# A change to a kernel

A Trainium2 kernel in raw Bass for eight cores. Each change is traced through the code before it is run; then its result is given, and at the end why.

## The inputs

The reference program's inputs, by name, type and shape, before any split over the cores:

~~~text
x: float32 [16, 256, 128]
ctx_1024: float32 [16, 64, 128]
mask_BxS2_bf0: bool [16, 64]
mask_BxS2_bk0: bool [16, 64]
g_xattn: float32 [2]
g_ffn: float32 [2]
L0_xattn_Wq: float32 [128, 128]
L0_xattn_bq: float32 [128]
L0_xattn_Wk: float32 [128, 128]
L0_xattn_bk: float32 [128]
L0_xattn_Wv: float32 [128, 128]
L0_xattn_bv: float32 [128]
L0_xattn_Wo: float32 [128, 128]
L0_xattn_bo: float32 [128]
L0_ffn_router_w: float32 [128, 4]
L0_ffn_router_b: float32 [4]
L0_ffn_w1: float32 [4, 128, 512]
L0_ffn_w3: float32 [4, 128, 512]
L0_ffn_w2: float32 [4, 512, 128]
L1_xattn_ln_x_w: float32 [128]
L1_xattn_ln_x_b: float32 [128]
L1_xattn_ln_l_w: float32 [128]
L1_xattn_ln_l_b: float32 [128]
L1_xattn_Wq: float32 [128, 512]
L1_xattn_Wkv: float32 [128, 1024]
L1_xattn_q_scale: float32 [64]
L1_xattn_k_scale: float32 [64]
L1_xattn_Wo: float32 [512, 128]
L1_xattn_ln_o_w: float32 [128]
L1_xattn_ln_o_b: float32 [128]
L1_ffn_Wg: float32 [8, 128]
L1_ffn_routing_bias: float32 [8]
L1_ffn_W1: float32 [8, 341, 128]
L1_ffn_W2: float32 [8, 341, 128]
L1_ffn_W3: float32 [8, 128, 341]
L1_ffn_Ws1: float32 [341, 128]
L1_ffn_Ws2: float32 [341, 128]
L1_ffn_Ws3: float32 [128, 341]
~~~

## The kernel

This version passes the check below. Parts that the changes do not touch are left out, as marked.

~~~python
from contextlib import ExitStack
import concourse.bass as bass
import numpy as np
from concourse import mybir
F32 = mybir.dt.float32
F32R = mybir.dt.float32r
I32 = mybir.dt.int32
U8 = mybir.dt.uint8
ACT = mybir.ActivationFunctionType
ALU = mybir.AluOpType
AX = mybir.AxisListType
P = 128
NCORES = 8
NB, NT, NCTX = 16 // NCORES, 256, 64
TOK, CTX = NB * NT, NB * NCTX
TILES = TOK // P
H0, C0 = 16, 8
H1, C1 = 8, 64
INNER = H1 * C1
KEYS = NT + NCTX
F0, F1 = 512, 341
# ... lines 22 to 31 stand in the diff
    _n += _w
NROWS = _n
# ... lines 34 to 36 left out
        self.gates = experts
# ... lines 38 to 42 left out
        self.units = -(-self.hidden // P)
# ... lines 44 to 62 left out
    def at(self, u):
        return u * 3 * P
    def unit_cols(self, u):
        return 2 * self.width[u] + P
# ... lines 67 to 72 left out
L0 = Layer("f0", E0, F0, E0, K0, 2)
L1 = Layer("f1", E1 + 1, F1, E1, K1, 3)
SEL_AT = {L0.name: 0, L1.name: len(L0.patterns) * P}
SEL_COLS = (len(L0.patterns) + len(L1.patterns)) * P
SEL_ROWS = P
WA_COLS = 3 * INNER
def pieces(cols, step):
    return [(at, min(step, cols - at)) for at in range(0, cols, step)]
def by_units(L, n):
# ... lines 82 to 88 stand in the diff
    cos = np.repeat(np.cos(t), 2, axis=1)
    sin = np.repeat(np.sin(t), 2, axis=1)
    sin[:, ::2] *= -1.0
    cos, sin = (np.tile(a, (1, H0)).T.astype(np.float32) for a in (cos, sin))
    scale = np.float32(C0 ** -0.5)
    rope = np.concatenate([cos[:, :NCTX], sin[:, :NCTX], cos[:, QPOS:] * scale, sin[:, QPOS:] * scale], 1)
# ... lines 95 to 101 stand in the diff
    for L in (L0, L1):
# ... lines 103 to 112 stand in the diff
    f = lambda *parts: np.ascontiguousarray(np.concatenate(parts, 1))
    wq, wk = a["L0_xattn_Wq"], a["L0_xattn_Wk"]
    both = lambda v: np.tile(v, P // C1)
    colv = {"bq": a["L0_xattn_bq"], "bq_swap": a["L0_xattn_bq"][swap], "bk": a["L0_xattn_bk"],
# ... lines 117 to 123 stand in the diff
    cat9 = lambda shared, w: np.concatenate([shared[None], w])
    def ffn(L, up, gate, down):
        e, h = (np.array(v) for v in zip(*L.order))
        rows = np.zeros((L.units * P, P), np.float32)
        rows[:L.hidden] = down[e, h]
        ups, gates = up[e, :, h].T, gate[e, :, h].T
        return f(*(part for u in range(L.units) for part in (
            ups[:, u * P:u * P + L.width[u]], gates[:, u * P:u * P + L.width[u]], rows[u * P:(u + 1) * P])))
    n1 = lambda n: cat9(a[f"L1_ffn_Ws{n}"], a[f"L1_ffn_W{n}"]).transpose(0, 2, 1)
    return {
        "x": a["x"].reshape(TOK, P),
        "ctxT": np.ascontiguousarray(a["ctx_1024"].reshape(CTX, P).T),
        "ctx": np.ascontiguousarray(a["ctx_1024"].reshape(CTX, P)),
        "wA": f(wq, wq[:, swap], wk, wk[:, swap], a["L0_xattn_Wv"], a["L0_xattn_Wo"]).reshape(P, 6, P),
# ... lines 138 to 143 stand in the diff
        "wo1": np.ascontiguousarray(a["L1_xattn_Wo"].reshape(4, P, P).transpose(1, 0, 2)),
        "w0": ffn(L0, a["L0_ffn_w1"], a["L0_ffn_w3"], a["L0_ffn_w2"]),
# ... lines 146 to 148 left out
def build(nc, ins, out):
    ctx = ExitStack()
    ds = bass.ds
    with ctx:
        def sb(name, shape, dt=F32, scope=ctx):
            return scope.enter_context(nc.sbuf_tensor(name, shape, dt))
        def sem(name):
            return ctx.enter_context(nc.semaphore(name))
        x = sb("x_res", [P, TILES, P])
        eye = sb("eye", [P, P])
        cst = sb("cst", [P, NCST])
        sel = sb("sel", [SEL_ROWS, SEL_COLS], F32R)
        rows = sb("rows", [P, NROWS])
# ... lines 162 to 173 stand in the diff
        g2 = sb("g2", [P, TILES, P], F32R)
        def split_weights(name, n, scope):
# ... lines 176 to 179 left out
        wa_raw, wa_lo, wa_hi = split_weights("wa", WA_COLS, ctx)
        w1_raw, w1_lo, w1_hi = split_weights("w1", L1.cols, ctx)
        scope_b = ExitStack()
        xs_hi, xs_lo = (sb(n, [P, TOK], F32R, scope=scope_b) for n in ("xs_hi", "xs_lo"))
# ... lines 184 to 192 left out
        w0_raw, w0_lo, w0_hi = split_weights("w0", L0.cols, scope_b)
        scope_b.close()
        scope_a = ExitStack()
        ctxr = sb("ctxr", [P, P], scope=scope_a)
        ctx_stat, ctx_mv = sb("ctx_stat", [P, 6], scope=scope_a), sb("ctx_mv", [P, 2], scope=scope_a)
        ctx32, ctxT = sb("ctx32", [P, CTX], scope=scope_a), sb("ctxT", [P, CTX], scope=scope_a)
        wA = sb("wA", [P, 6, P], scope=scope_a)
        krope, ktmp = sb("krope", [P, CTX], scope=scope_a), sb("ktmp", [P, CTX], scope=scope_a)
        mneg = sb("mneg", [P, NCTX], scope=scope_a)
# ... lines 202 to 218 stand in the diff
        key_row = sb("key_row", [P, NB, KEYS], scope=scope_c)
# ... lines 220 to 236 left out
        bank = [ctx.enter_context(nc.psum_tensor(f"bank{i}", [P, 512], F32)) for i in range(8)]
        def C(name):
            a, b = CST[name]
            return cst[:, a:b]
        def col(name):
            k = COLS.index(name)
            return cols[:, k:k + 1]
        def row(name):
            a, b = ROW_AT[name]
# ... lines 246 to 264 stand in the diff
        c_setup, c_xn, c_t, c_lat32, c_hi, c_lo, c_proj, c_qk, c_sq, c_ss, c_v, c_rq, c_kcn, c_kn, c_turned, c_tq, c_tk = (
            sem(n) for n in (
                "c_setup", "c_rows", "c_rows_turned", "c_lat32", "c_kv_hi", "c_kv_lo", "c_projected", "c_qk_read",
                "c_squares", "c_sums", "c_values_read", "c_norms", "c_ctx_keys_normed", "c_keys_normed", "c_qk_turned", "c_qT", "c_kT"))
        c_s, c_sm, c_nb, c_exp, c_rd, c_pn, c_pt, c_p0, c_p1, c_p2, c_pv, c_o, c_y, c_yd, c_x = (sem(n) for n in (
            "c_scores", "c_masked", "c_bias", "c_exp", "c_sum_reciprocals", "c_p_normed", "c_p_turned", "c_pT0",
            "c_pT1", "c_pT2", "c_pv", "c_oT", "c_y", "c_y_read", "c_x"))
        class FfnSems:
            def __init__(self, L):
                self.rows, self.turned, self.x_hi, self.x_lo, self.logits, self.shifted, self.gate_exp, self.gates, \
                    self.gates_turned, self.gT, self.up, self.silu, self.h, self.gated, self.hi, self.lo, self.down, \
                    self.spread, self.y_read, self.y_turned, self.x = (sem(f"{L.name}_{n}") for n in (
# ... lines 277 to 279 left out
        S_OF = {L0.name: FfnSems(L0), L1.name: FfnSems(L1)}
# ... lines 281 to 289 left out
        WORK = START + RAMP + [w for both in BESIDE_SLOT.values() for part in both for w in part] + END
# ... lines 291 to 313 left out
        def _(sp):
# ... lines 315 to 328 stand in the diff
            for n, (at, width) in enumerate(W1_PIECES):
                sp.dma_start(w1_raw[:, at:at + width], ins["w1"][:, at:at + width]).then_inc(w1_loaded[n], 16)
            rows_out = out.rearrange("(t p) d -> p t d", p=P)
            for b in range(NB):
# ... lines 333 to 339 stand in the diff
                return pool.tensor_tensor(lo[:, at:at + width], raw[:, at:at + width],
                                          hi[:, at:at + width].bitcast(F32), ALU.subtract)
            def w1_lo_part(u):
                pool.wait_ge(w1_hi_made, u + 1)
                lo_part(w1_raw, w1_hi, w1_lo, L1.at(u), L1.unit_cols(u)).then_inc(w1_lo_made, 1)
            def h_low(L, u):
                S, w = S_OF[L.name], L.width[u]
                if u >= HS_BUFS:
                    pool.wait_ge(S.down, u - HS_BUFS + 1)
                pool.wait_ge(S.hi, u + 1)
                pool.tensor_tensor(h_lo[0:w, u % HS_BUFS, :], h32[0:w, u % H_BUFS, :],
                                   h_hi[0:w, u % HS_BUFS, :].bitcast(F32), ALU.subtract).then_inc(S.lo, 1)
            def p_normed(m, t):
                pool.wait_ge(c_rd, 2 * m + t + 1)
                for it in (2 * t, 2 * t + 1):
# ... lines 355 to 372 stand in the diff
            pool.tensor_tensor(keys, keys, rqb[:, 1, 0:H1].unsqueeze(2).to_broadcast([P, H1, C1]), ALU.mult)\
                .then_inc(c_kcn, 1)
            for m in range(SLOTS):
                for t in range(2):
                    p_normed(m, t)
                for u in rest[m * len(rest) // SLOTS:(m + 1) * len(rest) // SLOTS]:
                    w1_lo_part(u)
            for u in range(L1.units):
# ... lines 381 to 447 stand in the diff
                    mm.then_inc(c_kvc, 1)
            def ffn(L, w_hi, w_lo, split_done):
                S, G = S_OF[L.name], L.gates
                def logits():
                    pe.wait_ge(S.x_lo, 1)
                    r0 = 0 if L is L0 else 2 * E0
# ... lines 454 to 477 left out
                def down(u):
                    w, at = L.width[u], L.at(u) + 2 * L.width[u]
                    pe.wait_ge(S.hi, u + 1)
                    for q, (wt, ht) in enumerate(((w_hi, h_hi), (w_lo, h_hi), (w_hi, h_lo))):
                        if q == 2:
                            pe.wait_ge(S.lo, u + 1)
# ... lines 484 to 489 stand in the diff
                mm.then_inc(S.turned, 1)
                pe.wait_ge(S.x_hi, 1)
                for u in range(L.units):
                    up(u)
                    if u == GATES_IN:
                        pe.wait_ge(S.gates, 1)
# ... lines 496 to 593 left out
            def pass_c():
# ... lines 595 to 619 left out
                    c_values(m)
# ... lines 621 to 632 stand in the diff
            keep_clock_up(4)
            ffn(L1, w1_hi, w1_lo, lambda u: pe.wait_ge(w1_lo_made, u + 1))
        @block.scalar
# ... lines 636 to 680 stand in the diff
                act.activation(sq[:, 1, :], bank[1][:, :], ACT.Square).then_inc(c_csq, 1)
                act.wait_ge(c_kvc, 2)
                act.copy(vc32[:, :], bank[2][:, :]).then_inc(c_vc, 1)
            def ffn(L):
                S, E, G = S_OF[L.name], L.E, L.gates
# ... lines 686 to 691 left out
                def h_high(u):
# ... lines 693 to 697 left out
                        act.wait_ge(S.down, u - HS_BUFS + 1)
# ... lines 699 to 704 stand in the diff
                    silu(u)
                    if u == GATES_IN:
                        act.wait_ge(S.gates_turned, 1)
                        act.copy(gT[:, :], bank[X_BANK][:, :]).then_inc(S.gT, 1)
# ... lines 709 to 720 left out
                act.wait_ge(S.down, L.units)
                act.copy(acc[:, :], bank[Y_BANK][:, :]).then_inc(S.y_read, 1)
# ... lines 723 to 810 left out
        def _(dve):
            done = [0]
            def link(ins_):
                done[0] += 1
                ins_.then_inc(own, 1)
                dve.wait_ge(own, done[0])
            def rsqrt(v, n, mul=1.0, add=LN_EPS, least=None, buf=rs, at=0):
                a, y, s = (buf[:, k, at:at + n] for k in range(3))
                if least is None:
                    link(dve.tensor_scalar(a, v, mul, add, ALU.mult, ALU.add))
                else:
                    link(dve.tensor_scalar(a, v, least, None, ALU.max))
                link(dve.tensor_scalar(y.bitcast(I32), a.bitcast(I32), -0.5, float(MAGIC), ALU.mult, ALU.add))
                f = 3.0 / 8.0
                link(dve.tensor_tensor(s, y, y, ALU.mult))
                link(dve.tensor_tensor(s, s, a, ALU.mult))
                link(dve.scalar_tensor_tensor(out=s, in0=s, scalar=-10.0 / 3.0, in1=s, op0=ALU.add, op1=ALU.mult))
                link(dve.scalar_tensor_tensor(out=y, in0=s, scalar=5.0, in1=y, op0=ALU.add, op1=ALU.mult))
                link(dve.scalar_tensor_tensor(out=s, in0=y, scalar=-0.5 * f ** 3, in1=y, op0=ALU.mult, op1=ALU.mult))
                link(dve.tensor_tensor(s, s, a, ALU.mult))
                link(dve.scalar_tensor_tensor(out=y, in0=s, scalar=1.5 * f, in1=y, op0=ALU.add, op1=ALU.mult))
                return y
            def tile(t):
                return x[:, t, :]
# ... lines 835 to 841 left out
            def rows_in(tiles, mul=1.0, add=LN_EPS):
                some = range(TILES)[tiles]
                r = rsqrt(mv[:, tiles, 1], len(some), mul, add)
                for i, t in enumerate(some):
                    ins_ = dve.tensor_scalar(xn[:, t, :], tile(t), mv[:, t, 0:1], r[:, i:i + 1], ALU.subtract, ALU.mult)
# ... lines 847 to 856 stand in the diff
                for t in (1, 3):
                    dve.bn_stats(stat[:, t, :], tile(t))
                dve.wait_ge(ctx_loaded, 16)
                link(dve.bn_stats(stat[:, 2, :], ctxr[:, :]))
                for t in (1, 2, 3):
                    ins_ = dve.bn_aggr(mv[:, t, :], stat[:, t, :])
                link(ins_)
                r = rsqrt(mv[:, 1:4, 1], 3, at=1, buf=rs)
                for b in range(NB):
# ... lines 866 to 939 stand in the diff
                def route():
# ... lines 941 to 943 left out
                    bias, tri = ("router_b", "tri0") if L is L0 else ("routing_bias", "tri1")
# ... lines 945 to 968 left out
                    dve.tensor_tensor(g2[:, :, G:2 * G], ghot[:, :, 0:G], g2[:, :, 0:G].bitcast(F32), ALU.subtract)\
                       .then_inc(S.gates, 1)
                def hidden(u):
# ... lines 972 to 982 left out
                    ins_.then_inc(S.h, 1)
                def gate(u):
# ... lines 985 to 987 left out
                    h = h32[0:w, u % H_BUFS, :]
# ... lines 989 to 995 stand in the diff
                route()
# ... lines 997 to 1002 left out
                for b in range(NB):
                    xs = x[:, 2 * b:2 * b + 2, :]
                    y = bank[X_BANK][:, b * NT:(b + 1) * NT].rearrange("p (t d) -> p t d", t=2)
                    dve.tensor_tensor(xs, y, xs, ALU.add).then_inc(S.x, 1)
# ... lines 1007 to 1143 left out
    ins = {k: nc.dram_tensor(f"in_{k}", a.shape, mybir.dt.from_np(a.dtype), kind="ExternalInput").ap()
           for k, a in arrays[0].items()}
# ... lines 1146 to 1149 left out
~~~

## The check

Each version is built for the chip and then run in the instruction-level simulator with its race detector on. The run must end, and the outputs must be finite and agree with the reference within bounds. A version can fail by a data race, a semaphore race, a deadlock, NaN or inf, wrong values, a read of memory that it has not written, or a refusal by the build. The simulator fills memory that was never written with NaN and refuses most reads of bytes that still belong to an earlier tile.

## Change 1, to the kernel above

~~~diff
--- before.py
+++ after.py
@@ -22,10 +22,11 @@
 E0, K0, E1, K1 = 4, 2, 8, 4
 QPOS = NT - NCTX
 NEG = -float(np.finfo(np.float32).max)
+BARRED = -2.0 ** 100
 LN_EPS = 1e-5
 MAGIC = 0x5F3759DF
 COLS = ["bq", "bq_swap", "bk", "bk_swap", "bv", "ln_l_w", "ln_l_b", "ln_x_w", "ln_x_b", "q_scale", "k_scale"]
-ROWS = {"bo": P, "bv": P, "router_b": E0, "routing_bias": E1, "ln_o_w": P, "ln_o_b": P, "g": 4}
+ROWS = {"router_b": E0, "routing_bias": E1, "ln_o_w": P, "ln_o_b": P, "g": 4}
 ROW_AT, _n = {}, 0
 for _k, _w in ROWS.items():
     ROW_AT[_k] = (_n, _n + _w)
@@ -82,7 +83,7 @@
     return [(L.at(u), sum(L.unit_cols(v) for v in range(u, min(u + n, L.units)))) for u in range(0, L.units, n)]
 W0_UNITS, W1_UNITS = 2, 3
 W0_PIECES, WA_PIECES, W1_PIECES = by_units(L0, W0_UNITS), pieces(WA_COLS, WA_COLS // 2), by_units(L1, W1_UNITS)
-W1_IN_L0 = 8
+W0_EARLY, W0_NEXT, W1_IN_L0 = 10, 2, 5
 def constants():
     inv = (1.0 / np.float32(10000.0) ** (np.arange(0, C0, 2, dtype=np.float32) / C0)).astype(np.float32)
     t = np.arange(NT, dtype=np.float32)[:, None] * inv[None, :]
@@ -95,7 +96,7 @@
     eye = np.eye(P, dtype=np.float32)
     p = np.arange(P)
     head_of = (p[:, None] // C0 % 4 == np.arange(4)[None, :]).astype(np.float32)
-    vhalf = (p[:, None] // 64 == np.arange(16)[None, :] // C0).astype(np.float32)
+    vsel = (p[:, None] // 64 + 2 * (np.arange(64)[None, :] // 32) == np.arange(64)[None, :] % 32 // C0).astype(np.float32)
     barred = (np.arange(NCTX)[None, :] > p[:, None] % 64).astype(np.float32)
     tri0, tri1 = (np.tile(np.tril(np.ones((n, n), np.float32), -1).reshape(1, n * n), (P, 1)) for n in (E0, E1))
     sel = np.zeros((SEL_ROWS, SEL_COLS), np.float32)
@@ -103,10 +104,10 @@
         for n, owners in enumerate(L.patterns):
             for i, e in enumerate(owners):
                 sel[[e, L.gates + e], SEL_AT[L.name] + n * P + i] = 1.0
-    return {"eye": eye, "cst": np.ascontiguousarray(np.concatenate([rope, head_of, vhalf, barred, tri0, tri1], 1)
+    return {"eye": eye, "cst": np.ascontiguousarray(np.concatenate([rope, head_of, vsel, barred, tri0, tri1], 1)
                                                     .astype(np.float32)), "sel": sel}
 CST = {"cos_k": (0, 64), "sin_k": (64, 128), "cos_q": (128, 192), "sin_q": (192, 256),
-       "head_of": (256, 260), "vhalf": (260, 276), "barred": (276, 340), "tri0": (340, 356), "tri1": (356, 420)}
+       "head_of": (256, 260), "vsel": (260, 324), "barred": (324, 388), "tri0": (388, 404), "tri1": (404, 468)}
 NCST = CST["tri1"][1]
 def lay_out(a):
     swap = np.arange(P) ^ 1
@@ -117,7 +118,7 @@
             "bk_swap": a["L0_xattn_bk"][swap], "bv": a["L0_xattn_bv"], "ln_l_w": a["L1_xattn_ln_l_w"],
             "ln_l_b": a["L1_xattn_ln_l_b"], "ln_x_w": a["L1_xattn_ln_x_w"], "ln_x_b": a["L1_xattn_ln_x_b"],
             "q_scale": both(a["L1_xattn_q_scale"]), "k_scale": both(a["L1_xattn_k_scale"])}
-    rowv = {"bo": a["L0_xattn_bo"], "bv": a["L0_xattn_bv"], "router_b": a["L0_ffn_router_b"],
+    rowv = {"router_b": a["L0_ffn_router_b"],
             "routing_bias": a["L1_ffn_routing_bias"], "ln_o_w": a["L1_xattn_ln_o_w"], "ln_o_b": a["L1_xattn_ln_o_b"],
             "g": np.concatenate([a["g_xattn"], a["g_ffn"]])}
     pad, keep = a["mask_BxS2_bf0"], a["mask_BxS2_bk0"]
@@ -138,6 +139,7 @@
         **constants(),
         "rows": np.ascontiguousarray(np.broadcast_to(np.concatenate([rowv[k] for k in ROWS])[None], (P, NROWS))),
         "cols": np.ascontiguousarray(np.stack([colv[k] for k in COLS], 1)),
+        "line": np.concatenate([a["L0_xattn_bo"], a["L0_xattn_bv"], np.ones(P, np.float32)])[None].astype(np.float32),
         "pad": np.ascontiguousarray(np.repeat(pad.reshape(NB, 1, NCTX), 64, 1).reshape(P, NCTX)),
         "kmask": np.ascontiguousarray(np.broadcast_to(keep[None], (P, NB, NCTX))),
         "rw": f(a["L0_ffn_router_w"], a["L1_ffn_Wg"].T),
@@ -162,12 +164,13 @@
         cols = sb("cols", [P, len(COLS)])
         rw = sb("rw", [P, E0 + E1])
         rw_r = sb("rw_r", [P, 2 * (E0 + E1)], F32R)
+        line = sb("line", [1, 3 * P])
         pad = sb("pad", [P, NCTX], U8)
         kmask = sb("kmask", [P, NB, NCTX], U8)
         wo1 = sb("wo1", [P, 4, P])
         tg = sb("tg", [P, 4])
         stat, mv = sb("stat", [P, TILES, 6]), sb("mv", [P, TILES, 2])
-        rs = sb("rs", [P, 3, TILES])
+        rs, nmr = sb("rs", [P, 3, TILES]), sb("nmr", [P, TILES])
         xn = sb("xn", [P, TILES, P])
         ctx_hi, ctx_lo = (sb(n, [P, CTX], F32R) for n in ("ctx_hi", "ctx_lo"))
         warm = sb("warm", [P, 1])
@@ -202,17 +205,14 @@
         mctx, omT = sb("mctx", [P, NB], scope=scope_a), sb("omT", [P, NB], scope=scope_a)
         xqT = sb("xqT", [P, NB, NCTX], scope=scope_a)
         qr1, qr2, qT = (sb(n, [P, NB, NCTX], scope=scope_a) for n in ("qr1", "qr2", "qT"))
-        ctxdup = sb("ctxdup", [P, NB, 2, NCTX], scope=scope_a)
-        vtmp = sb("vtmp", [P, NB * P], scope=scope_a)
-        vbd = sb("vbd", [P, NB, 8, 16], scope=scope_a)
+        vbd = sb("vbd", [P, NB * 4, 2, 32], scope=scope_a)
         kbd = sb("kbd", [P, NB, 4, NCTX], scope=scope_a)
         sm, pr = sb("sm", [P, H0, NCTX], scope=scope_a), sb("pr", [P, H0, NCTX], scope=scope_a)
-        sred = sb("sred", [P, 3, H0], scope=scope_a)
+        sred = sb("sred", [P, H0], scope=scope_a)
         pT = sb("pT", [P, 8, P], scope=scope_a)
-        on = sb("on", [P, P], scope=scope_a)
+        per_sum = sb("per_sum", [P, NB, NCTX], scope=scope_a)
         om_rows = sb("om_rows", [P, NB, P], scope=scope_a)
         oT = sb("oT", [P, NB, P], scope=scope_a)
-        ytmp = sb("ytmp", [P, NB, P], scope=scope_a)
         scope_a.close()
         scope_c = ExitStack()
         kc32, vc32 = (sb(n, [P, INNER], scope=scope_c) for n in ("kc32", "vc32"))
@@ -246,19 +246,23 @@
             return rows[:, a:b]
         def wide(ap, n):
             return ap.unsqueeze(1).to_broadcast([P, n, ap.shape[1]])
-        ctx_loaded, xq_loaded, xr_loaded, small_loaded, late_loaded, sel_loaded, stored = (sem(n) for n in (
-            "ctx_loaded", "xq_loaded", "xr_loaded", "small_loaded", "late_loaded", "sel_loaded", "stored"))
+        ctx_loaded, ctxT_loaded, eye_loaded, xq_loaded, xr_loaded, wq_loaded, wk_loaded, wvo_loaded, tables_loaded, \
+            line_loaded, rows_loaded, rw_loaded, late_loaded, sel_loaded, stored = (sem(n) for n in (
+                "ctx_loaded", "ctxT_loaded", "eye_loaded", "xq_loaded", "xr_loaded", "wq_loaded", "wk_loaded",
+                "wvo_loaded", "tables_loaded", "line_loaded", "rows_loaded", "rw_loaded", "late_loaded", "sel_loaded",
+                "stored"))
         w0_loaded = [sem(f"w0_loaded_{i}") for i in range(len(W0_PIECES))]
         wa_loaded = [sem(f"wa_loaded_{i}") for i in range(len(WA_PIECES))]
         w1_loaded = [sem(f"w1_loaded_{i}") for i in range(len(W1_PIECES))]
         w0_hi_made, wa_hi_made, w1_hi_made = sem("w0_hi_made"), sem("wa_hi_made"), sem("w1_hi_made")
         w0_lo_made, wa_lo_made, w1_lo_made = (sem(n) for n in ("w0_lo_made", "wa_lo_made", "w1_lo_made"))
         rw_ready, gate_ready, own = sem("rw_ready"), sem("gate_ready"), sem("dve_own")
-        a_k, a_kdone, a_om, a_early, a_earlyx, a_ctxdup, a_xq, a_t, a_xqT, a_qp, a_vp, a_q, a_kb, a_s, a_sm, a_exp, \
-            a_pt, a_pT, a_pv, a_on, a_ot, a_oT, a_y, a_x = (sem(n) for n in (
-                "a_k_products", "a_ctx_sums", "a_uniform_rows", "a_early_products", "a_early_x", "a_ctxdup", "a_xq",
-                "a_xq_turned", "a_xqT", "a_q_products", "a_v_products", "a_q", "a_vbd", "a_scores", "a_masked",
-                "a_exp", "a_p_turned", "a_pT", "a_pv", "a_on", "a_o_turned", "a_oT", "a_y", "a_x"))
+        a_k, a_mctx, a_mean, a_om, a_early, a_xq, a_t, a_xqT, a_qp, a_vp, a_barred, a_q, a_vbd, a_s, a_sm, a_exp, \
+            a_pt, a_pT0, a_pT1, a_sum, a_pv, a_ou, a_oT, a_y, a_nmr, a_rows, pool_own = (sem(n) for n in (
+                "a_k_products", "a_ctx_sums", "a_mean_values", "a_uniform_rows", "a_early_products", "a_xq",
+                "a_xq_turned", "a_xqT", "a_q_products", "a_v_products", "a_barred", "a_q", "a_vbd", "a_scores",
+                "a_shifted", "a_exp", "a_p_turned", "a_pT0", "a_pT1", "a_sums", "a_pv", "a_uniform_part", "a_oT", "a_y",
+                "a_row_means", "a_early_rows", "pool_own"))
         c_csq, c_cn, c_ct, c_c32, c_chi, c_clo, c_kvc, c_kc, c_vc = (sem(n) for n in (
             "c_ctx_squares", "c_ctx_rows", "c_ctx_turned", "c_ctx32", "c_ctx_hi", "c_ctx_lo", "c_ctx_products", "c_ctx_keys",
             "c_ctx_values"))
@@ -315,14 +319,13 @@
             rows_x = ins["x"].rearrange("(b t p) d -> p t b d", p=P, t=2)
             tiles_x = x[:, :, :].rearrange("p (b t) d -> p t b d", t=2)
             sp.dma_start(tiles_x[:, 1], rows_x[:, 1]).then_inc(xq_loaded, 16)
-            sp.dma_start(ctxr[:, :], ins["ctx"]).then_inc(ctx_loaded, 16)
-            for dst, name in ((ctxT[:, :], "ctxT"), (eye[:, :], "eye"), (wA[:, :, :], "wA"), (cols[:, :], "cols"),
-                              (rows[:, :], "rows"), (cst[:, :], "cst"), (pad[:, :], "pad")):
-                sp.dma_start(dst, ins[name]).then_inc(small_loaded, 16)
+            for at, loaded in ((0, wq_loaded), (2, wk_loaded), (4, wvo_loaded)):
+                sp.dma_start(wA[:, at:at + 2, :], ins["wA"][:, at:at + 2, :]).then_inc(loaded, 16)
+            sp.dma_start(rows[:, :], ins["rows"]).then_inc(rows_loaded, 16)
             sp.dma_start(tiles_x[:, 0], rows_x[:, 0]).then_inc(xr_loaded, 16)
             for n, (at, width) in enumerate(W0_PIECES):
                 sp.dma_start(w0_raw[:, at:at + width], ins["w0"][:, at:at + width]).then_inc(w0_loaded[n], 16)
-            for dst, name in ((kmask[:, :, :], "kmask"), (rw[:, :], "rw"), (wo1[:, :, :], "wo1")):
+            for dst, name in ((kmask[:, :, :], "kmask"), (wo1[:, :, :], "wo1")):
                 sp.dma_start(dst, ins[name]).then_inc(late_loaded, 16)
             for n, (at, width) in enumerate(WA_PIECES):
                 sp.dma_start(wa_raw[:, at:at + width], ins["wa"][:, at:at + width]).then_inc(wa_loaded[n], 16)
@@ -333,7 +336,7 @@
                 sp.wait_ge(S_OF[L1.name].x, b + 1)
                 sp.dma_start(rows_out[:, 2 * b:2 * b + 2, :], x[:, 2 * b:2 * b + 2, :]).then_inc(stored, 16)
             sp.wait_ge(stored, 16 * NB)
-        SMALL, LATE = 7 * 16, 3 * 16
+        TABLES, LATE = 3 * 16, 2 * 16
         @block.gpsimd
         def _(pool):
             def lo_part(raw, hi, lo, at, width):
@@ -355,18 +358,39 @@
                     p = sc[:, m % 3, it, :]
                     ins_ = pool.tensor_tensor(p, p, smalls[m % 3][:, 3, it:it + 1].to_broadcast([P, KEYS]), ALU.mult)
                 ins_.then_inc(c_pn, 1)
-            for n, piece in enumerate(W0_PIECES):
-                if n == 2:
-                    pool.dma_start(sel[:, :], ins["sel"]).then_inc(sel_loaded, 16)
-                pool.wait_ge(w0_hi_made, n + 1)
-                lo_part(w0_raw, w0_hi, w0_lo, *piece).then_inc(w0_lo_made, 1)
-            for n, piece in enumerate(WA_PIECES):
+            def w0_lo_part(u):
+                pool.wait_ge(w0_hi_made, u + 1)
+                lo_part(w0_raw, w0_hi, w0_lo, L0.at(u), L0.unit_cols(u)).then_inc(w0_lo_made, 1)
+            def wa_lo_part(n):
                 pool.wait_ge(wa_hi_made, n + 1)
-                lo_part(wa_raw, wa_hi, wa_lo, *piece).then_inc(wa_lo_made, 1)
-            for u in range(L0.units):
+                lo_part(wa_raw, wa_hi, wa_lo, *WA_PIECES[n]).then_inc(wa_lo_made, 1)
+            pool.dma_start(sel[:, :], ins["sel"]).then_inc(sel_loaded, 16)
+            pool.wait_ge(rw_loaded, 16)
+            for r0, c0, n in ((0, 0, E0), (2 * E0, E0, E1)):
+                pool.tensor_copy(rw_r[:, r0:r0 + n], rw[:, c0:c0 + n]).then_inc(pool_own, 1)
+            pool.wait_ge(pool_own, 2)
+            for r0, c0, n in ((0, 0, E0), (2 * E0, E0, E1)):
+                ins_ = pool.tensor_tensor(rw_r[:, r0 + n:r0 + 2 * n], rw[:, c0:c0 + n],
+                                          rw_r[:, r0:r0 + n].bitcast(F32), ALU.subtract)
+            ins_.then_inc(rw_ready, 1)
+            pool.wait_ge(a_q, 1)
+            pool.wait_ge(c_chi, 1)
+            pool.tensor_tensor(ctx_lo[:, :], ctx32[:, :], ctx_hi[:, :].bitcast(F32), ALU.subtract).then_inc(c_clo, 1)
+            for u in range(W0_EARLY):
+                w0_lo_part(u)
+            pool.wait_ge(S_OF[L0.name].rows, 1)
+            for u in range(W0_EARLY, W0_EARLY + W0_NEXT):
+                w0_lo_part(u)
+            pool.wait_ge(S_OF[L0.name].gates, 1)
+            h_low(L0, 0)
+            for u in range(1, L0.units):
+                if W0_EARLY + W0_NEXT + u // 2 < L0.units and u % 2:
+                    w0_lo_part(W0_EARLY + W0_NEXT + u // 2)
                 h_low(L0, u)
-                if u % 2:
-                    w1_lo_part(u // 2)
+                if u in (8, 10):
+                    wa_lo_part(u // 2 - 4)
+                if u >= L0.units - W1_IN_L0:
+                    w1_lo_part(u - L0.units + W1_IN_L0)
             rest = list(range(W1_IN_L0, L1.units))
             pool.wait_ge(c_rq, 1)
             keys = kc32[:, :].rearrange("p (h c) -> p h c", h=H1)
@@ -381,67 +405,92 @@
                 h_low(L1, u)
         @block.tensor
         def _(pe):
-            def keep_clock_up(n):
+            def keep_clock_up(n, spare=wo1[:, :, :]):
                 for _ in range(n):
-                    pe.matmul(bank[0][:, :], eye[:, :], wo1[:, :, :].rearrange("p a b -> p (a b)"), start=True, stop=True)
+                    pe.matmul(bank[0][:, :], eye[:, :], spare.rearrange("p a b -> p (a b)"), start=True, stop=True)
             def pass_a():
-                pe.wait_ge(small_loaded, SMALL)
-                pe.matmul(bank[1][:, 0:CTX], wA[:, 2, :], ctxT[:, :], start=True, stop=True)
-                pe.matmul(bank[1][:, CTX:2 * CTX], wA[:, 3, :], ctxT[:, :], start=True, stop=True).then_inc(a_k, 1)
-                pe.wait_ge(a_ctxdup, 1)
-                for b in range(NB):
-                    mm = pe.matmul(bank[2][:, b * P:(b + 1) * P], ctxdup[:, b, :, :].rearrange("p a b -> p (a b)"),
-                                   wA[:, 4, :], start=True, stop=True)
-                mm.then_inc(a_vp, 1)
+                bo, bv, ones = (line[0:1, k * P:(k + 1) * P] for k in range(3))
+                pe.wait_ge(ctxT_loaded, 16)
+                pe.wait_ge(wk_loaded, 16)
+                pe.matmul(bank[6][:, 0:CTX], wA[:, 2, :], ctxT[:, :], start=True, stop=True)
+                pe.matmul(bank[6][:, CTX:2 * CTX], wA[:, 3, :], ctxT[:, :], start=True, stop=True).then_inc(a_k, 1)
+                pe.wait_ge(eye_loaded, 16)
                 pe.wait_ge(a_xq, 1)
                 for b in range(NB):
                     mm = pe.transpose(bank[0][:, b * P:(b + 1) * P], xn[:, 2 * b + 1, :], eye[:, :])
                 mm.then_inc(a_t, 1)
+                pe.wait_ge(line_loaded, 16)
+                pe.wait_ge(wvo_loaded, 16)
+                for b in range(NB):
+                    for d in range(2):
+                        to = bank[7][64 * d:64 * d + 64, b * P:(b + 1) * P]
+                        pe.matmul(to, ctxT[:, b * NCTX:(b + 1) * NCTX], wA[:, 4, :], start=True, stop=False)
+                        mm = pe.matmul(to, ones[:, 0:NCTX], bv, start=False, stop=True)
+                mm.then_inc(a_vp, 1)
+                pe.wait_ge(wq_loaded, 16)
                 pe.wait_ge(a_xqT, 1)
                 qin = xqT[:, :, :].rearrange("p a b -> p (a b)")
                 pe.matmul(bank[0][:, 256:384], wA[:, 0, :], qin, start=True, stop=True)
                 pe.matmul(bank[0][:, 384:512], wA[:, 1, :], qin, start=True, stop=True).then_inc(a_qp, 1)
-                pe.wait_ge(a_kdone, 1)
-                pe.matmul(bank[5][:, 0:NB], wA[:, 4, :], mctx[:, :], start=True, stop=True).then_inc(a_k, 1)
+                pe.wait_ge(a_mctx, 1)
+                pe.matmul(bank[5][:, 0:NB], wA[:, 4, :], mctx[:, :], start=True, stop=True).then_inc(a_mean, 1)
                 pe.wait_ge(c_cn, 1)
-                pe.transpose(bank[6][:, 0:CTX], ctxr[:, :], eye[:, :]).then_inc(c_ct, 1)
+                pe.transpose(bank[6][:, 256:256 + CTX], ctxr[:, :], eye[:, :]).then_inc(c_ct, 1)
+                pe.wait_ge(a_barred, 1)
+                for g in range(4):
+                    for b in range(NB):
+                        half = slice(64 * b, 64 * b + 64)
+                        pe.matmul(bank[1 + g][half, 0:256], eye[half, half],
+                                  mneg[half, :].unsqueeze(1).to_broadcast([64, 4, NCTX]), start=True, stop=False,
+                                  skip_group_check=True)
                 pe.wait_ge(a_q, 1)
                 for g in range(4):
                     for b in range(NB):
                         mm = pe.matmul(bank[1 + g][64 * b:64 * b + 64, 0:256], qT[32 * g:32 * g + 32, b, :],
                                        kbd[32 * g:32 * g + 32, b, :, :].rearrange("p a b -> p (a b)"),
-                                       start=True, stop=True)
+                                       start=False, stop=True, skip_group_check=True)
                     mm.then_inc(a_s, 1)
                 pe.wait_ge(a_om, 1)
                 for b in range(NB):
-                    mm = pe.matmul(bank[0][:, b * P:(b + 1) * P], om_rows[:, b, :], wA[:, 5, :], start=True, stop=True)
+                    to = bank[0][:, b * P:(b + 1) * P]
+                    pe.matmul(to, om_rows[:, b, :], wA[:, 5, :], start=True, stop=False)
+                    mm = pe.matmul(to, ones, bo, start=False, stop=True)
                 mm.then_inc(a_early, 1)
+                pe.wait_ge(c_c32, 1)
                 for g in range(4):
                     pe.wait_ge(a_exp, g + 1)
-                    if g == 0:
-                        pe.wait_ge(c_c32, 1)
-                        pe.wait_ge(a_om, 1)
                     for h in (2 * g, 2 * g + 1):
                         mm = pe.transpose(bank[5 + h // 4][:, (h % 4) * P:(h % 4 + 1) * P],
                                           pr[:, 2 * h:2 * h + 2, :].rearrange("p a b -> p (a b)"), eye[:, :])
                     if g % 2:
                         mm.then_inc(a_pt, 1)
-                pe.wait_ge(a_kb, 1)
-                for h in range(8):
-                    if h % 4 == 0:
-                        pe.wait_ge(a_pT, h // 4 + 1)
-                    for b in range(NB):
-                        mm = pe.matmul(bank[7][64 * b:64 * b + 64, 16 * h:16 * h + 16], pT[:, h, 64 * b:64 * b + 64],
-                                       vbd[:, b, h, :], start=True, stop=True)
+                pe.wait_ge(a_vbd, 1)
+                pe.wait_ge(a_sm, 4)
+                for k, done in ((0, a_pT0), (1, a_pT1)):
+                    pe.wait_ge(done, 1)
+                    for h in range(4 * k, 4 * k + 4):
+                        i, o = divmod(h, 2)
+                        mm = pe.matmul(bank[7][32 * i:32 * i + 32, 256:384], C("vsel")[:, 32 * o:32 * o + 32], pT[:, h, :],
+                                       start=(o == 0), stop=(o == 1), skip_group_check=True)
+                    mm.then_inc(a_sum, 1)
+                    for h in range(4 * k, 4 * k + 4):
+                        i, o = divmod(h, 2)
+                        for b in range(NB):
+                            mm = pe.matmul(bank[1][32 * i:32 * i + 32, 64 * b:64 * b + 64], vbd[:, 4 * b + i, o, :],
+                                           pT[:, h, 64 * b:64 * b + 64], start=(o == 0), stop=(o == 1),
+                                           skip_group_check=True)
                 mm.then_inc(a_pv, 1)
-                pe.wait_ge(a_on, 1)
-                pe.transpose(bank[7][:, P:2 * P], on[:, :], eye[:, :]).then_inc(a_ot, 1)
+                for b in range(NB):
+                    pe.matmul(bank[2][:, b * P:(b + 1) * P], ones, bo, start=True, stop=False, skip_group_check=True)
+                pe.wait_ge(a_ou, 1)
                 pe.wait_ge(a_oT, 1)
                 for b in range(NB):
-                    mm = pe.matmul(bank[5][:, b * P:(b + 1) * P], oT[:, b, :], wA[:, 5, :], start=True, stop=True)
+                    mm = pe.matmul(bank[2][:, b * P:(b + 1) * P], oT[:, b, :], wA[:, 5, :], start=False, stop=True,
+                                   skip_group_check=True)
                 mm.then_inc(a_y, 1)
             def c_context():
                 pe.wait_ge(wa_lo_made, len(WA_PIECES))
+                pe.wait_ge(c_clo, 1)
                 for to, w0 in ((bank[1], INNER), (bank[2], 2 * INNER)):
                     for q, (xt, wt) in enumerate(((ctx_hi, wa_hi), (ctx_hi, wa_lo), (ctx_lo, wa_hi))):
                         mm = pe.matmul(to[:, :], xt[:, :], wt[:, w0:w0 + INNER], start=(q == 0), stop=(q == 2))
@@ -484,6 +533,8 @@
                         mm = pe.matmul(bank[Y_BANK][:, :], wt[0:w, at:at + P], ht[0:w, u % HS_BUFS, :],
                                        start=(u == 0 and q == 0), stop=(u == L.units - 1 and q == 2))
                     mm.then_inc(S.down, 1)
+                if L is L0:
+                    pe.wait_ge(a_rows, 1)
                 pe.wait_ge(S.rows, 1)
                 for t in range(TILES):
                     mm = pe.transpose(bank[X_BANK][:, t * P:(t + 1) * P], xn[:, t, :], eye[:, :])
@@ -621,12 +672,12 @@
                 for w in END:
                     c_work(w)
             pass_a()
-            pe.wait_ge(late_loaded, LATE)
-            keep_clock_up(4)
+            keep_clock_up(3, wA[:, 0:4, :])
             pe.wait_ge(rw_ready, 1)
             pe.wait_ge(sel_loaded, 16)
-            ffn(L0, w0_hi, w0_lo, lambda u: pe.wait_ge(w0_lo_made, u // W0_UNITS + 1))
+            ffn(L0, w0_hi, w0_lo, lambda u: pe.wait_ge(w0_lo_made, u + 1))
             c_context()
+            pe.wait_ge(late_loaded, LATE)
             keep_clock_up(3)
             pass_c()
             pe.wait_ge(c_yd, NB)
@@ -636,45 +687,53 @@
         def _(act):
             def hi_part(raw, hi, at, width):
                 return act.copy(hi[:, at:at + width], raw[:, at:at + width])
-            def w0_hi_part(n):
-                act.wait_ge(w0_loaded[n], 16)
-                hi_part(w0_raw, w0_hi, *W0_PIECES[n]).then_inc(w0_hi_made, 1)
+            def w0_hi_part(u):
+                act.wait_ge(w0_loaded[u // W0_UNITS], 16)
+                hi_part(w0_raw, w0_hi, L0.at(u), L0.unit_cols(u)).then_inc(w0_hi_made, 1)
             def w1_hi_part(u):
                 act.wait_ge(w1_loaded[u // W1_UNITS], 16)
                 hi_part(w1_raw, w1_hi, L1.at(u), L1.unit_cols(u)).then_inc(w1_hi_made, 1)
             def pass_a():
-                act.wait_ge(small_loaded, SMALL)
-                for d in range(2):
-                    ins_ = act.copy(ctxdup[:, :, d, :], ctxT[:, :].rearrange("p (b j) -> p b j", b=NB))
-                ins_.then_inc(a_ctxdup, 1)
-                act.activation(tg[:, :], row("g"), ACT.Tanh).then_inc(gate_ready, 1)
+                act.dma_start(ctxT[:, :], ins["ctxT"]).then_inc(ctxT_loaded, 16)
+                act.dma_start(ctxr[:, :], ins["ctx"]).then_inc(ctx_loaded, 16)
+                act.dma_start(eye[:, :], ins["eye"]).then_inc(eye_loaded, 16)
+                for dst, name in ((cst[:, :], "cst"), (cols[:, :], "cols"), (pad[:, :], "pad")):
+                    act.dma_start(dst, ins[name]).then_inc(tables_loaded, 16)
+                act.dma_start(line[:, :], ins["line"]).then_inc(line_loaded, 16)
+                act.dma_start(rw[:, :], ins["rw"]).then_inc(rw_loaded, 16)
                 act.wait_ge(a_t, 1)
                 act.copy(xqT[:, :, :], bank[0][:, 0:256].rearrange("p (b j) -> p b j", b=NB)[:, :, P - NCTX:P])\
                    .then_inc(a_xqT, 1)
+                act.wait_ge(rows_loaded, 16)
+                act.activation(tg[:, :], row("g"), ACT.Tanh).then_inc(gate_ready, 1)
+                act.wait_ge(tables_loaded, TABLES)
+                act.wait_ge(a_mean, 1)
+                act.activation(omT[:, :], bank[5][:, 0:NB], ACT.Identity, scale=1.0 / NCTX, bias=col("bv"))\
+                   .then_inc(a_mean, 1)
                 act.wait_ge(c_ct, 1)
-                act.activation(ctx32[:, :], bank[6][:, 0:CTX], ACT.Identity, scale=col("ln_x_w"),
+                act.activation(ctx32[:, :], bank[6][:, 256:256 + CTX], ACT.Identity, scale=col("ln_x_w"),
                                bias=col("ln_x_b")).then_inc(c_c32, 1)
+                act.wait_ge(a_mean, 2)
+                act.copy(om_rows[:, :, :], omT[:, :].unsqueeze(2).to_broadcast([P, NB, P])).then_inc(a_om, 1)
                 act.wait_ge(c_c32, 1)
                 act.copy(ctx_hi[:, :], ctx32[:, :]).then_inc(c_chi, 1)
-                for n in range(len(W0_PIECES) - 1):
-                    w0_hi_part(n)
+                early = 5
+                for u in range(early):
+                    w0_hi_part(u)
                 for g in range(4):
                     part = slice(4 * g, 4 * g + 4)
                     act.wait_ge(a_sm, g + 1)
                     act.activation(pr[:, part, :], sm[:, part, :], ACT.Exp).then_inc(a_exp, 1)
-                w0_hi_part(len(W0_PIECES) - 1)
-                for k in range(2):
-                    act.wait_ge(a_pt, k + 1)
-                    act.copy(pT[:, 4 * k:4 * k + 4, :].rearrange("p a b -> p (a b)"), bank[5 + k][:, :])\
-                       .then_inc(a_pT, 1)
-                for n, piece in enumerate(WA_PIECES):
-                    act.wait_ge(wa_loaded[n], 16)
-                    hi_part(wa_raw, wa_hi, *piece).then_inc(wa_hi_made, 1)
-                act.wait_ge(a_om, 1)
-                act.copy(oT[:, :, 0:P - NCTX], om_rows[:, :, 0:P - NCTX])
-                act.wait_ge(a_ot, 1)
-                act.copy(oT[:, :, P - NCTX:P], bank[7][:, P:2 * P].rearrange("p (b j) -> p b j", b=NB))\
-                   .then_inc(a_oT, 1)
+                act.wait_ge(a_pt, 1)
+                act.copy(pT[:, 0:4, :].rearrange("p a b -> p (a b)"), bank[5][:, :]).then_inc(a_pT0, 1)
+                act.copy(oT[:, :, 0:P - NCTX], omT[:, :].unsqueeze(2).to_broadcast([P, NB, P - NCTX])).then_inc(a_ou, 1)
+                for u in range(early, L0.units):
+                    w0_hi_part(u)
+                act.wait_ge(a_nmr, 1)
+                for t in (0, 2):
+                    ins_ = act.activation(xn[:, t, :], x[:, t, :], ACT.Identity, scale=rs[:, 1, t:t + 1],
+                                          bias=nmr[:, t:t + 1])
+                ins_.then_inc(a_rows, 1)
             def c_context_in():
                 act.wait_ge(c_kvc, 1)
                 act.copy(kc32[:, :], bank[1][:, :])
@@ -699,6 +758,10 @@
                     act.copy(h_hi[0:w, u % HS_BUFS, :], h32[0:w, u % H_BUFS, :]).then_inc(S.hi, 1)
                 act.wait_ge(S.turned, 1)
                 act.copy(xs_hi[:, :], bank[X_BANK][:, :]).then_inc(S.x_hi, 1)
+                if L is L0:
+                    for n, piece in enumerate(WA_PIECES):
+                        act.wait_ge(wa_loaded[n], 16)
+                        hi_part(wa_raw, wa_hi, *piece).then_inc(wa_hi_made, 1)
                 act.wait_ge(S.shifted, 1)
                 act.activation(gex[:, :, 0:E], lgd[:, :, 0:E], ACT.Exp).then_inc(S.gate_exp, 1)
                 for u in range(L.units):
@@ -847,10 +910,8 @@
                 return ins_
             def a_add(product, t):
                 xs = x[:, :, :].rearrange("p (b t) d -> p t b d", t=2)[:, t]
-                link(dve.tensor_tensor(ytmp[:, :, :], product.rearrange("p (b d) -> p b d", b=NB), wide(row("bo"), NB),
-                                       ALU.add))
-                return dve.scalar_tensor_tensor(out=xs, in0=ytmp[:, :, :], scalar=tg[:, 0:1], in1=xs,
-                                                op0=ALU.mult, op1=ALU.add)
+                return dve.scalar_tensor_tensor(out=xs, in0=product.rearrange("p (b d) -> p b d", b=NB),
+                                                scalar=tg[:, 0:1], in1=xs, op0=ALU.mult, op1=ALU.add)
             def pass_a():
                 link(dve.memset(g2[:, :, :].bitcast(F32), 0.0))
                 dve.wait_ge(xq_loaded, 16)
@@ -866,74 +927,63 @@
                     t = 2 * b + 1
                     ins_ = dve.tensor_scalar(xn[:, t, :], tile(t), mv[:, t, 0:1], r[:, t - 1:t], ALU.subtract, ALU.mult)
                 ins_.then_inc(a_xq, 1)
-                dve.tensor_scalar(ctxr[:, :], ctxr[:, :], mv[:, 2, 0:1], r[:, 1:2], ALU.subtract, ALU.mult)\
-                   .then_inc(c_cn, 1)
-                dve.wait_ge(small_loaded, SMALL)
-                dve.tensor_reduce(mctx[:, :], ctxT[:, :].rearrange("p (b j) -> p b j", j=NCTX), AX.X, ALU.add)\
-                   .then_inc(a_kdone, 1)
-                link(dve.tensor_tensor(mneg[:, :], pad[:, :], C("barred"), ALU.max))
-                dve.tensor_scalar(mneg[:, :], mneg[:, :], NEG, None, ALU.mult)
+                dve.wait_ge(tables_loaded, TABLES)
                 dve.wait_ge(a_k, 1)
                 b3 = lambda a: a.rearrange("p (b j) -> p b j", j=NCTX)
                 kr = b3(krope[:, :])
-                dve.scalar_tensor_tensor(out=kr, in0=b3(bank[1][:, 0:CTX]), scalar=col("bk"), in1=wide(C("cos_k"), NB),
+                dve.scalar_tensor_tensor(out=kr, in0=b3(bank[6][:, 0:CTX]), scalar=col("bk"), in1=wide(C("cos_k"), NB),
                                          op0=ALU.add, op1=ALU.mult)
-                link(dve.scalar_tensor_tensor(out=b3(ktmp[:, :]), in0=b3(bank[1][:, CTX:2 * CTX]), scalar=col("bk_swap"),
+                link(dve.scalar_tensor_tensor(out=b3(ktmp[:, :]), in0=b3(bank[6][:, CTX:2 * CTX]), scalar=col("bk_swap"),
                                               in1=wide(C("sin_k"), NB), op0=ALU.add, op1=ALU.mult))
                 link(dve.tensor_tensor(krope[:, :], krope[:, :], ktmp[:, :], ALU.add))
-                for h in range(4):
-                    dve.tensor_scalar(kbd[:, :, h, :], kr, C("head_of")[:, h:h + 1], None, ALU.mult)
-                dve.wait_ge(a_vp, 1)
-                link(dve.tensor_tensor(vtmp[:, :].rearrange("p (b c) -> p b c", b=NB),
-                                       bank[2][:, 0:256].rearrange("p (b c) -> p b c", b=NB), wide(row("bv"), NB), ALU.add))
+                dve.tensor_tensor(kbd[:, :, :, :], kr.unsqueeze(2).to_broadcast([P, NB, 4, NCTX]),
+                                  C("head_of").unsqueeze(1).unsqueeze(3).to_broadcast([P, NB, 4, NCTX]), ALU.mult)
+                link(dve.tensor_tensor(mneg[:, :], pad[:, :], C("barred"), ALU.max))
+                dve.tensor_scalar(mneg[:, :], mneg[:, :], BARRED, None, ALU.mult).then_inc(a_barred, 1)
                 dve.wait_ge(a_qp, 1)
                 dve.scalar_tensor_tensor(out=qr1[:, :, :], in0=b3(bank[0][:, 256:384]), scalar=col("bq"),
                                          in1=wide(C("cos_q"), NB), op0=ALU.add, op1=ALU.mult)
                 link(dve.scalar_tensor_tensor(out=qr2[:, :, :], in0=b3(bank[0][:, 384:512]), scalar=col("bq_swap"),
                                               in1=wide(C("sin_q"), NB), op0=ALU.add, op1=ALU.mult))
-                link(dve.tensor_tensor(qT[:, :, :], qr1[:, :, :], qr2[:, :, :], ALU.add))
-                dve.engine_nop().then_inc(a_q, 1)
-                dve.wait_ge(a_k, 2)
-                link(dve.tensor_scalar(omT[:, :], bank[5][:, 0:NB], 1.0 / NCTX, col("bv"), ALU.mult, ALU.add))
-                dve.tensor_copy(om_rows[:, :, :], omT[:, :].unsqueeze(2).to_broadcast([P, NB, P])).then_inc(a_om, 1)
-                dve.tensor_tensor(vbd[:, :, :, :].rearrange("p b h c -> p (b h) c"),
-                                  vtmp[:, :].rearrange("p (h c) -> p h c", c=16), wide(C("vhalf"), 16),
-                                  ALU.mult).then_inc(a_kb, 1)
+                dve.tensor_tensor(qT[:, :, :], qr1[:, :, :], qr2[:, :, :], ALU.add).then_inc(a_q, 1)
+                dve.tensor_scalar(ctxr[:, :], ctxr[:, :], mv[:, 2, 0:1], r[:, 1:2], ALU.subtract, ALU.mult)\
+                   .then_inc(c_cn, 1)
+                dve.wait_ge(ctxT_loaded, 16)
+                dve.tensor_reduce(mctx[:, :], ctxT[:, :].rearrange("p (b j) -> p b j", j=NCTX), AX.X, ALU.add)\
+                   .then_inc(a_mctx, 1)
+                dve.wait_ge(a_vp, 1)
+                dve.tensor_tensor(vbd[:, :, :, :],
+                                  bank[7][:, 0:256].rearrange("p (g c) -> p g c", c=32).unsqueeze(2)
+                                  .to_broadcast([P, NB * 4, 2, 32]),
+                                  C("vsel").rearrange("p (o c) -> p o c", o=2).unsqueeze(1).to_broadcast([P, NB * 4, 2, 32]),
+                                  ALU.mult).then_inc(a_vbd, 1)
                 for g in range(4):
                     part = slice(4 * g, 4 * g + 4)
+                    scores = bank[1 + g][:, 0:256].rearrange("p (h j) -> p h j", h=4)
                     dve.wait_ge(a_s, g + 1)
-                    link(dve.tensor_tensor(sm[:, part, :], bank[1 + g][:, 0:256].rearrange("p (h j) -> p h j", h=4),
-                                           wide(mneg[:, :], 4), ALU.add))
-                    link(dve.tensor_reduce(sred[:, 0, part], sm[:, part, :], AX.X, ALU.max))
-                    dve.tensor_tensor(sm[:, part, :], sm[:, part, :],
-                                      sred[:, 0, part].unsqueeze(2).to_broadcast([P, 4, NCTX]), ALU.subtract)\
-                       .then_inc(a_sm, 1)
+                    link(dve.tensor_reduce(sred[:, part], scores, AX.X, ALU.max))
+                    dve.tensor_tensor(sm[:, part, :], scores, sred[:, part].unsqueeze(2).to_broadcast([P, 4, NCTX]),
+                                      ALU.subtract).then_inc(a_sm, 1)
                 dve.wait_ge(gate_ready, 1)
                 dve.wait_ge(a_early, 1)
                 dve.wait_ge(xr_loaded, 16)
                 link(a_add(bank[0][:, 0:256], 0))
-                dve.wait_ge(a_exp, 4)
-                link(dve.tensor_reduce(sred[:, 1, :], pr[:, :, :], AX.X, ALU.add))
-                link(dve.reciprocal(sred[:, 2, :], sred[:, 1, :]))
                 row_stats((0, 2))
-                dve.wait_ge(c_chi, 1)
-                dve.tensor_tensor(ctx_lo[:, :], ctx32[:, :], ctx_hi[:, :].bitcast(F32), ALU.subtract).then_inc(c_clo, 1)
+                dve.wait_ge(a_pt, 2)
+                dve.tensor_copy(pT[:, 4:8, :].rearrange("p a b -> p (a b)"), bank[6][:, :]).then_inc(a_pT1, 1)
+                dve.wait_ge(a_sum, 2)
+                link(dve.reciprocal(per_sum[:, :, :].rearrange("p b j -> p (b j)"), bank[7][:, 256:384]))
                 dve.wait_ge(a_pv, 1)
-                dve.tensor_tensor(on[:, :].rearrange("p (h c) -> p h c", h=H0),
-                                  bank[7][:, 0:P].rearrange("p (h c) -> p h c", h=H0),
-                                  sred[:, 2, :].unsqueeze(2).to_broadcast([P, H0, C0]), ALU.mult).then_inc(a_on, 1)
-                dve.wait_ge(late_loaded, LATE)
-                for r0, c0, n in ((0, 0, E0), (2 * E0, E0, E1)):
-                    ins_ = dve.tensor_copy(rw_r[:, r0:r0 + n], rw[:, c0:c0 + n])
-                link(ins_)
-                for r0, c0, n in ((0, 0, E0), (2 * E0, E0, E1)):
-                    ins_ = dve.tensor_tensor(rw_r[:, r0 + n:r0 + 2 * n], rw[:, c0:c0 + n],
-                                             rw_r[:, r0:r0 + n].bitcast(F32), ALU.subtract)
-                ins_.then_inc(rw_ready, 1)
-                rows_in(slice(0, TILES, 2))
+                dve.tensor_tensor(oT[:, :, P - NCTX:P], b3(bank[1][:, 0:P]), per_sum[:, :, :], ALU.mult).then_inc(a_oT, 1)
                 dve.wait_ge(a_y, 1)
-                link(a_add(bank[5][:, 0:256], 1))
+                link(a_add(bank[2][:, 0:256], 1))
                 row_stats((1, 3))
+                r = rsqrt(mv[:, :, 1], TILES)
+                dve.scalar_tensor_tensor(out=nmr[:, :], in0=mv[:, :, 0], scalar=-1.0, in1=r, op0=ALU.mult, op1=ALU.mult)\
+                   .then_inc(a_nmr, 1)
+                for t in (1, 3):
+                    ins_ = dve.tensor_scalar(xn[:, t, :], tile(t), mv[:, t, 0:1], r[:, t:t + 1], ALU.subtract, ALU.mult)
+                ins_.then_inc(S_OF[L0.name].rows, 1)
             def ffn(L):
                 S, E, G, sh = S_OF[L.name], L.E, L.gates, L.shared
                 hot = ghot[:, :, sh:sh + E]
@@ -989,7 +1039,8 @@
                     dve.wait_ge(S.spread, p + 1)
                     dve.wait_ge(S.h, u + 1)
                     dve.tensor_tensor(h, h, bank[G_BANKS[p % 2]][0:w, :], ALU.mult).then_inc(S.gated, 1)
-                rows_in(slice(1, TILES, 2) if L is L0 else slice(2, TILES)).then_inc(S.rows, 1)
+                if L is L1:
+                    rows_in(slice(2, TILES)).then_inc(S.rows, 1)
                 dve.wait_ge(S.x_hi, 1)
                 dve.tensor_tensor(xs_lo[:, :], bank[X_BANK][:, :], xs_hi[:, :].bitcast(F32), ALU.subtract)\
                    .then_inc(S.x_lo, 1)
~~~

### Trace

1. The diff, in its order:
- Constants and inputs: `BARRED`, `vsel` (64 columns, replacing `vhalf`), a `line` input (bo, bv, ones); rows lose bo and bv.
- Buffers: `line` and `nmr` are added. In scope_a, `ctxdup`, `vtmp`, `on` and `ytmp` go, `vbd` doubles, `per_sum` comes.
- Semaphores: `small_loaded` is split into several; the a_* set is renamed, with `pool_own` new.
- SP and ACT: loads move between the queues.
- Pool: it takes the router split, the `ctx_lo` subtraction and per-unit w0 low parts.
- PE: pass A uses bank 6 for keys and bank 7 for values and sums, puts mask matmuls in banks 1-4, PV in bank 1 and the output in bank 2. The spare matmuls after pass A read `wA`.
- ACT: it makes omT, om_rows, pT half 0 and the rows of tiles 0 and 2.
- DVE: fewer steps; it makes pT half 1, `nmr` and `S.rows` at the end of pass A.

2. Space. scope_a changes by -1024 (`ctxdup`) -1024 (`vtmp`) +1024 (`vbd`) -128 (`sred`) -512 (`on`) +512 (`per_sum`) -1024 (`ytmp`) = -2176 bytes. It follows `scope_b.close()`, so it reuses scope_b's bytes and now reaches less far toward `w0_raw`. `line` adds 1536 bytes per partition and `nmr` little. Nothing visible fails here.

3. Loads. `TABLES` = 48 for cst, cols and pad; DVE and ACT wait for all 48. `LATE` = 32 for kmask and wo1. PE waits ctxT, wk, eye, line, wvo and wq, each 16, before use. `C("vsel")` on PE comes after `a_vbd`, which DVE gives after its tables wait. `rw` is waited for by Pool. `rows` is waited for before the Tanh. These all close.

4. Counts. `a_mean`: PE makes 1, ACT waits 1, its activation makes 2, ACT waits 2; the second increment follows the first. `a_sum` and `a_pt` reach 2 from PE alone. `w0_lo_made` counts units: 10 early, 2 next, then at odd u the unit 12 + u//2 while below `L0.units`. Pool's early part needs `w0_hi_made` from ACT, which does not wait on Pool in pass A. No cycle shows.

5. Bank conflicts. Bank 6: DVE reads the keys before `c_cn`, and PE's transpose to columns 256:384 follows `c_cn`; ACT reads it and gives `c_c32` before PE's turn of `pr`. Bank 7: DVE's read gives `a_vbd` before PE's sums. Bank 1: PV follows `a_sm` 4. Bank 0: `a_q` and then DVE's first `a_add`, which precedes `a_oT`, order the reuse. Bank 5: ACT's read of the mean precedes its Exp. These close.

6. Mask matmuls. Bank 1+g gets `start=True` at partitions 64b, so b=0 and b=1 clear different quadrants. The scores then add with `start=False`. -2^100 is a power of two and finite; a wholly barred row subtracts its own maximum and gives 0. This closes.

7. PV accumulation. The loop has h outside and b inside, with `start=(o == 0)`. For h=0: i=0, o=0; b=0 writes bank1[0:32, 0:64] with start, then b=1 writes bank1[0:32, 64:128] with start. The Trainium skill (PSUM) says a first matmul clears the written bits of the whole 2 KiB bank in each quadrant it touches. So b=1's start clears b=0's bits. For h=1, o=1, b=0 with `start=False` finds a clear bit and overwrites: the o=0 product of batch 0 is lost. The b=1 columns still add. `vbd[:, 4 * b + i, 0, :]` and `vbd[:, 4 * b + i, 1, :]` select different heads through `vsel`, so half of batch 0's heads become zero. `skip_group_check=True` on these lines declines the check. Under the stated rule, this gives wrong finite values.

8. The output group has the same form: two `start=True` bias matmuls into bank2 columns 0:128 and 128:256, all quadrants, then `start=False` products. Batch 0's bias bits are cleared by the second start, so batch 0 loses bo. The early rows in bank 0 are safe, since each b finishes start and stop before the next b begins.

9. The `ctx_lo` move. Pool now reads `ctx32[:, :]` after `a_q` and `c_chi`. Who next writes those bytes? scope_a begins ctxr (512 bytes), ctx_stat (24), ctx_mv (8), ctx32 (512); scope_b begins xs_hi (512 × 4 = 2048). With the closed scope's space reused from its start, ctx32 lies inside xs_hi. ACT writes xs_hi in `act.copy(xs_hi[:, :], bank[X_BANK][:, :])` after `S.turned`.

10. Is Pool's read ordered before that write? `S.turned` comes from PE after `a_rows` (ACT), `S.rows` (DVE), `rw_ready` and `sel_loaded`. Pool gives `rw_ready` before the subtraction, and `sel_loaded` belongs to a DMA issued earlier still. The printed DVE and ACT pass A wait on nothing that Pool signals. The first printed wait for `c_clo` is in `c_context`, after the whole of `ffn(L0, ...)`. `w0_lo_made` is handed to ffn as `split_done`; its call is in left-out lines, but `up(u)` runs after `pe.wait_ge(S.x_hi, 1)`, too late for this write. Before the change DVE made `ctx_lo` itself, ahead of giving `S.rows`, which ordered the read. That edge has gone.

11. Other scope_a users against the same writes: PE's `keep_clock_up(3, wA[:, 0:4, :])` precedes the transposes that give `S.turned`; the skill states that matmuls complete in program order, so this closes. ACT's own writes and DVE's reads precede `a_rows` and `S.rows`. Only Pool is loose.

12. Weighing. Two faults stand. The read of ctx32 by Pool against ACT's write of xs_hi has no ordering edge on any schedule, and a race detector meets it when layer 0's feed-forward part begins, before outputs are compared. In time Pool would probably read well before the write, so a detector that looks only at actual overlap would miss it. The cleared bits of steps 7 and 8 then give wrong values at the comparison. The forecast is a data race first, with wrong values as the next candidate.

Verdict before the run: it fails with a data race (chance of passing: 12 in 100).

### Result

The version failed with a data race.

~~~text
RaceCondition: Single-core race (core 0)
WRITE(xs_hi) without proper synchronization with prior op READ(ctx32) which is Pool instruction #11, but this WRITE is only synchronized with Pool instructions through #10.
Prior Instruction I-94 :  PL TensorTensor wait:S[c_ctx_hi]>=1 out=[dt.float32r@ctx_lo_set:[[128, 128], [1, 128]]] in=[dt.float32@ctx32_set:[[128, 128], [1, 128]], dt.float32@ctx_hi_set:[[128, 128], [1, 128]]] op=AluOpType.subtract  update:S[c_ctx_lo]++1
Current Instruction I-1603 : ACT TensorCopy wait:S[f0_turned]>=1 out=[dt.float32r@xs_hi_set:[[512, 128], [1, 512]]] in=[dt.float32@bank7_set:[[512, 128], [1, 512]]]  update:S[f0_x_hi]++1
~~~

## Trying a fix

Step 10 found it: Pool #11 (I-94) reads `ctx32`; ACT's I-1603, waiting for `f0_turned`, knows Pool only through #10. ACT must wait for `c_clo` first. The patch also closes steps 7 and 8's groups one by one and restores DVE's dropped `late_loaded` wait.

~~~diff
--- before.py
+++ after.py
@@ -474,16 +474,15 @@
                                        start=(o == 0), stop=(o == 1), skip_group_check=True)
                     mm.then_inc(a_sum, 1)
-                    for h in range(4 * k, 4 * k + 4):
-                        i, o = divmod(h, 2)
+                    for i in (2 * k, 2 * k + 1):
                         for b in range(NB):
-                            mm = pe.matmul(bank[1][32 * i:32 * i + 32, 64 * b:64 * b + 64], vbd[:, 4 * b + i, o, :],
-                                           pT[:, h, 64 * b:64 * b + 64], start=(o == 0), stop=(o == 1),
-                                           skip_group_check=True)
+                            for o in range(2):
+                                mm = pe.matmul(bank[1][32 * i:32 * i + 32, 64 * b:64 * b + 64], vbd[:, 4 * b + i, o, :],
+                                               pT[:, 2 * i + o, 64 * b:64 * b + 64], start=(o == 0), stop=(o == 1),
+                                               skip_group_check=True)
                 mm.then_inc(a_pv, 1)
-                for b in range(NB):
-                    pe.matmul(bank[2][:, b * P:(b + 1) * P], ones, bo, start=True, stop=False, skip_group_check=True)
                 pe.wait_ge(a_ou, 1)
                 pe.wait_ge(a_oT, 1)
                 for b in range(NB):
+                    pe.matmul(bank[2][:, b * P:(b + 1) * P], ones, bo, start=True, stop=False, skip_group_check=True)
                     mm = pe.matmul(bank[2][:, b * P:(b + 1) * P], oT[:, b, :], wA[:, 5, :], start=False, stop=True,
                                    skip_group_check=True)
@@ -758,4 +757,6 @@
                     act.copy(h_hi[0:w, u % HS_BUFS, :], h32[0:w, u % H_BUFS, :]).then_inc(S.hi, 1)
                 act.wait_ge(S.turned, 1)
+                if L is L0:
+                    act.wait_ge(c_clo, 1)
                 act.copy(xs_hi[:, :], bank[X_BANK][:, :]).then_inc(S.x_hi, 1)
                 if L is L0:
@@ -1052,4 +1053,6 @@
                             gate(v)
                 dve.wait_ge(S.y_turned, 1)
+                if L is L0:
+                    dve.wait_ge(late_loaded, LATE)
                 for b in range(NB):
                     xs = x[:, 2 * b:2 * b + 2, :]
~~~

Pool gives `c_clo` after `a_q`, `c_chi` and the router loads, none of which needs ACT's feed-forward part, so the new wait cannot close a cycle. DVE's writes of `xs_lo` follow `S.x_hi` and inherit the order. Each PSUM group now ends before the next start in its quadrant. The `late_loaded` wait uses the full 32 and adds no dependency loop. The remaining risk is another race in left-out lines that this one hid. Chance of passing: 77 in 100.

The patched version passed the check.

The run confirms that the race report is gone and the outputs agree; the patched version was not run on a chip. The `c_clo` wait cures the fault. No run tested the regrouping or the `late_loaded` hunk alone, and the latter guesses at left-out readers of `kmask`. The bias matmuls now come after the waits for `a_ou` and `a_oT`, so PE can no longer issue them while it waits. PE could also wait for `c_clo` before `ffn(L0, ...)`.

## Why change 1 failed

The rule comes from the Trainium skill's architecture page: engines run in parallel and only semaphores order them. Before the change the subtraction stood on DVE, ahead of DVE's own signal for the rows, and was so ordered before the write.

A chip has the same missing edge, so the hazard is real there. How often the write would overtake the read was not measured.

The trace in hindsight. The forecast was right. Step 10 decided it, with step 9's overlap: the tensors before `ctx32` take 512 + 24 + 8 = 544 bytes, so `ctx32` lies inside the 2048 bytes of `xs_hi`, assuming packing from the scope's start. The -2176 bytes of step 2 recount correctly.

Steps 7 and 8 named a second fault, the written bits cleared by a second `start=True` in the same bank and quadrant. The failing run ended at the race, before any outputs were compared, so it neither shows nor rules out this fault. The patched version does not have it: for each batch the group is finished before the next begins, in bank 1 and in bank 2. As it mends both at once, its pass does not show what the race's cure alone would have given.

Step 9 rested on the allocator reusing a closed scope's bytes; the message bears that out. Step 12's timing remark was a guess.

To carry over. When a read moves to another engine, find the next write of those bytes, also under the name of another tensor that reuses them. Check that this write waits, directly or through other engines, for a signal that is given only after the moved read has completed.
